# A change to a kernel

A Trainium2 kernel in Tile. Each change is traced through the code before it is run; then its result is given, and at the end why.

## The inputs

From the reference program:

~~~python
kernel_name = 'mk_recurrent_d2_jaxref_r8_4ca49e'
~~~

The reference program's inputs, by name, type and shape:

~~~text
L0_attn_x: float32 [2, 1024, 256]
L0_attn_W_Q: float32 [256, 256]
L0_attn_W_K: float32 [128, 256]
L0_attn_W_V: float32 [128, 256]
L0_attn_W_O: float32 [256, 256]
L0_ffn_lut: float32 [16]
L0_ffn_gate_idx: int32 [688, 256]
L0_ffn_up_idx: int32 [688, 256]
L0_ffn_down_idx: int32 [256, 688]
L1_attn_Wx: float32 [256, 256]
L1_attn_Ww: float32 [256, 256]
L1_attn_bw: float32 [256]
L1_attn_Wk: float32 [256, 256]
L1_attn_Wv: float32 [256, 256]
L1_attn_Wr: float32 [256, 256]
L1_attn_Wout: float32 [256, 256]
L1_attn_gamma: float32 [256]
L1_attn_beta: float32 [256]
L1_ffn_gate_w: float32 [8, 256]
L1_ffn_expert_gate: float32 [8, 176, 256]
L1_ffn_expert_up: float32 [8, 176, 256]
L1_ffn_expert_down: float32 [8, 256, 176]
L1_ffn_shared_gate: float32 [352, 256]
L1_ffn_shared_up: float32 [352, 256]
L1_ffn_shared_down: float32 [256, 352]
~~~

## The kernel

This version passes the check below. Parts that the changes do not touch are left out, as marked.

~~~python
import math
from contextlib import ExitStack
import numpy as np
import concourse.bass as bass
import concourse.tile as tile
from concourse import mybir
from concourse.bass import ts
from concourse._compat import with_exitstack
F32 = mybir.dt.float32
I32 = mybir.dt.int32
AF = mybir.ActivationFunctionType
ALU = mybir.AluOpType
AX = mybir.AxisListType
P = 128
B = 2
S = 1024
NT = B * S
NTC = NT // P
CPB = S // P
E = 256
KC = E // P
NBLK = NT // 512
BC = 512 // P
EPS = 1e-5
HD = 16
KV = 8
SLOT = 32
NQT = 4
HS = 24
INTER = 688
LUT = 16
F0 = [(i * P, min(P, INTER - i * P)) for i in range((INTER + P - 1) // P)]
NF0 = len(F0)
NLEV = 7
NE = 8
EI = 176
EXP_CH = NE * EI
SH_CH = 2 * EI
MOE_CH = EXP_CH + SH_CH
F1 = [(i * P, min(P, MOE_CH - i * P)) for i in range((MOE_CH + P - 1) // P)]
NF1 = len(F1)
NFE = EXP_CH // P
C_ID, C_SEL, C_LEV, C_ST = 0, P, 2 * P, 2 * P + 8 * P
C_PRIO = C_ST + P
C_ALL = C_PRIO + NE
@with_exitstack
def two_layer_kernel(
    ctx: ExitStack,
    tc: tile.TileContext,
    x_d,
    wqkv_d,
    wo_d,
    rope_d,
    lut_d,
    idx_d,
    w1_d,
    gb_d,
# ... lines 58 to 66 left out
):
    nc = tc.nc
    pers = ctx.enter_context(tc.tile_pool(name="pers", bufs=1))
    big = ctx.enter_context(tc.tile_pool(name="big", bufs=3, space=bass.MemoryType.PSUM))
    acc = ctx.enter_context(tc.tile_pool(name="acc", bufs=2, space=bass.MemoryType.PSUM))
    def bank2(name):
        return big.tile([P, 2, 512], F32, tag="big", name=name)
    def bank1(name):
        return acc.tile([P, 512], F32, tag="acc", name=name)
    xs = pers.tile([P, NTC, E], F32, name="xs")
    x_v = x_d.rearrange("(c p) e -> p c e", p=P)
    for n in range(NBLK):
        nc.sync.dma_start(xs[:, ts(n, BC), :], x_v[:, ts(n, BC), :])
    cst = pers.tile([P, C_ALL], F32, name="cst")
    nc.gpsimd.dma_start(cst, cst_d)
    ident = cst[:, C_ID : C_ID + P]
    densel = cst[:, C_SEL : C_SEL + P]
    levels = cst[:, C_LEV : C_LEV + 8 * P]
    after = cst[:, C_ST : C_ST + P]
    prio = cst[:, C_PRIO : C_PRIO + NE]
    epst = pers.tile([P, 1], F32, name="epst")
    nc.vector.memset(epst, EPS)
    onet = pers.tile([P, 1], F32, name="onet")
    nc.vector.memset(onet, 1.0)
    xnT = pers.tile([P, KC, NT], F32, name="xnT")
    s_sb = pers.tile([P, NTC, E], F32, name="s_sb")
    small = ctx.enter_context(tc.tile_pool(name="small", bufs=2))
    def row_stats(mv, src, name):
        st = small.tile([P, 6], F32, tag="bst", name=f"bst_{name}", bufs=4)
        nc.vector.bn_stats(st, src)
        nc.vector.bn_aggr(mv, st)
    def inv_std(mv, n, name):
        sd = small.tile([P, NTC], F32, tag="sd", name=f"sd_{name}")
        nc.scalar.activation(sd[:, :n], mv[:, :n, 1], AF.Sqrt, bias=epst)
        rstd = small.tile([P, NTC], F32, tag="rstd", name=f"rstd_{name}")
        nc.vector.reciprocal(rstd[:, :n], sd[:, :n])
        return rstd
    def norm_stats(rows, name):
        mv = small.tile([P, NTC, 2], F32, tag="mv", name=f"mv_{name}")
        for k, src in enumerate(rows):
            row_stats(mv[:, k, :], src, f"{name}_{k}")
        return mv, inv_std(mv, len(rows), name)
    def normalize(out, src, mv, rstd, k):
        nc.vector.tensor_scalar(
            out, src, mv[:, k, 0:1], rstd[:, k : k + 1], ALU.subtract, ALU.mult
        )
    def transpose_block(srcs, name):
        ps = bank2(name)
        for kc in range(KC):
            for k, s in enumerate(srcs):
                nc.tensor.transpose(ps[:, kc, ts(k, P)], s[:, ts(kc, P)], ident)
        return ps
    with tc.tile_pool(name="ffw", bufs=1) as ffw:
        wlut = ffw.tile([P, 2 * KC * INTER + NF0 * E], F32, name="wlut")
        wg0 = wlut[:, 0 : KC * INTER].rearrange("p (k f) -> p k f", k=KC)
        wu0 = wlut[:, KC * INTER : 2 * KC * INTER].rearrange("p (k f) -> p k f", k=KC)
        wd0 = wlut[:, 2 * KC * INTER :].rearrange("p (k f) -> p k f", k=NF0)
        with tc.tile_pool(name="att", bufs=1) as att, tc.tile_pool(
            name="att2", bufs=2
        ) as att2:
            wqkv = att.tile([P, KC, 512], F32, name="wqkv")
            nc.scalar.dma_start(wqkv, wqkv_d)
            rope = att.tile([P, 2, CPB, 8], F32, name="rope")
            nc.scalar.dma_start(rope, rope_d)
            lut = att.tile([P, LUT], F32, name="lut")
            nc.gpsimd.dma_start(lut, lut_d)
            wo = att.tile([P, NQT, E], F32, name="wo")
            nc.gpsimd.dma_start(wo, wo_d)
            for n in range(NBLK):
                tcs = list(range(n * BC, (n + 1) * BC))
                mv, rstd = norm_stats([xs[:, t, :] for t in tcs], f"a{n}")
                rows = []
                for k, t in enumerate(tcs):
                    xn = att2.tile([P, E], F32, tag="xn", name=f"xn0_{t}", bufs=4)
                    normalize(xn, xs[:, t, :], mv, rstd, k)
                    rows.append(xn)
                ps = transpose_block(rows, f"xnTp_{n}")
                nc.scalar.copy(xnT[:, :, ts(n, 512)], ps)
            LSTEP = wlut.shape[1] // 16
            codes = {}
            def decode(piece, j):
                at = slice(piece * LSTEP, (piece + 1) * LSTEP)
                if j == 0:
                    codes[piece] = att2.tile([P, LSTEP], I32, tag="idx", name=f"idx_{piece}")
                    nc.sync.dma_start(codes[piece], idx_d[:, at])
                dst = wlut[:, at]
                if j:
                    dst = att2.tile([P, LSTEP], F32, tag="pick", name=f"pick_{piece}_{j}")
                nc.vector.tensor_scalar(
                    dst, codes[piece], float(j), lut[:, j : j + 1], ALU.is_equal, ALU.mult
                )
                if j:
                    nc.gpsimd.tensor_tensor(wlut[:, at], wlut[:, at], dst, ALU.add)
            vpad = att.tile([P, NTC, KV, SLOT], F32, name="vpad")
            nc.gpsimd.memset(vpad, 0.0)
            nc.gpsimd.memset(vpad[:, :, :, HD : HD + 1], 1.0)
            knat = []
            for k in range(2):
                kn = att.tile([P, KV, SLOT], F32, name=f"knat{k}")
                nc.gpsimd.memset(kn, 0.0)
                nc.gpsimd.memset(kn[:, :, HD : HD + 1], -1.0)
                knat.append(kn)
            def prepare(b):
                qn = att2.tile([P, CPB, 2 * KV, SLOT], F32, tag="qn", name=f"qn_{b}")
                nc.gpsimd.memset(qn, 0.0)
                kT = att2.tile([P, 2, S], F32, tag="kT", name=f"kT_{b}")
                for c in range(CPB):
                    t = b * CPB + c
                    ps = bank1(f"qkv_{t}")
                    for kc in range(KC):
                        nc.tensor.matmul(
                            ps,
                            xnT[:, kc, ts(t, P)],
                            wqkv[:, kc, :],
                            start=(kc == 0),
                            stop=(kc == KC - 1),
                        )
                    nc.scalar.copy(
                        vpad[:, t, :, 0:HD],
                        ps[:, 384:512].rearrange("p (k d) -> p k d", d=HD),
                    )
                    qk = ps[:, 0:384].rearrange("p (h d) -> p h d", d=8)
                    cs = att2.tile([P, 2, HS, 8], F32, tag="cs", name=f"cs_{t}")
                    sn = att2.tile([P, 2, HS, 8], F32, tag="sn", name=f"sn_{t}")
                    for dst, which in ((cs, 0), (sn, 1)):
                        nc.vector.tensor_tensor(
                            dst.rearrange("p a h d -> p (a h) d"),
                            qk,
                            rope[:, which, c : c + 1, :].to_broadcast([P, 2 * HS, 8]),
                            ALU.mult,
                        )
                    kn = knat[c % 2]
                    for dst, hs in (
                        (qn[:, c, :, :], slice(0, 2 * KV)),
                        (kn, slice(2 * KV, HS)),
                    ):
                        nc.gpsimd.tensor_tensor(
                            dst[:, :, 0:8], cs[:, 0, hs, :], sn[:, 1, hs, :], ALU.subtract
                        )
                        nc.gpsimd.tensor_tensor(
                            dst[:, :, 8:16], cs[:, 1, hs, :], sn[:, 0, hs, :], ALU.add
                        )
                    pk = bank1(f"kTp_{t}")
                    for j in range(2):
                        nc.tensor.transpose(pk[:, ts(j, P)], kn[:, ts(j, 4), :], ident)
                    nc.scalar.copy(
                        kT[:, :, ts(c, P)], pk[:, 0:256].rearrange("p (j s) -> p j s", j=2)
                    )
                return qn, kT
            groups = [(b, T) for b in range(B) for T in range(NQT)]
            qns, kTs, ctxs = {}, {}, {}
            def turn_queries(g, tag):
                b, T = groups[g]
                ps = bank2(f"{tag}p_{g}")
                for c in range(CPB):
                    nc.tensor.transpose(
                        ps[:, c // 4, ts(c % 4, P)], qns[b][:, c, ts(T, 4), :], ident
                    )
                qT = att2.tile([P, 2, 512], F32, tag=tag, name=f"{tag}_{g}")
                nc.scalar.copy(qT, ps)
                return qT
            def find_max(g, qT, u):
                b, T = groups[g]
                c, i = divmod(u, 4)
                at = slice(SLOT * i, SLOT * (i + 1))
                ps = bank2(f"mx_{g}_{u}")
                for h in range(2):
                    nc.tensor.matmul(
                        ps[:, h, :],
                        qT[at, c // 4, ts(c % 4, P)],
                        kTs[b][at, T // 2, ts(h, 512)],
                        start=True,
                        stop=True,
                    )
                nc.vector.tensor_reduce(
                    qns[b][:, c, 4 * T + i, HD : HD + 1], ps, AX.XY, ALU.max
                )
            def weigh(g, qT, u):
                b, T = groups[g]
                h, c, pair = u // 16, (u // 2) % 8, u % 2
                ps = bank2(f"sc_{g}_{u}")
                for k in range(2):
                    i = 2 * pair + k
                    at = slice(SLOT * i, SLOT * (i + 1))
                    nc.tensor.matmul(
                        ps[:, k, :],
                        kTs[b][at, T // 2, ts(c, P)],
                        qT[at, h, :],
                        start=True,
                        stop=True,
                    )
                e = att2.tile([P, 2, 512], F32, tag="e", name=f"e_{g}_{u}")
                nc.scalar.activation(e, ps, AF.Exp, scale=1.0 / math.sqrt(E))
                return e
            def gather(g, u, e, cx):
                b, T = groups[g]
                c, pair = (u // 2) % 8, u % 2
                for k in range(2):
                    i = 2 * pair + k
                    nc.tensor.matmul(
                        cx[SLOT * i : SLOT * (i + 1), :],
                        vpad[:, b * CPB + c, 4 * (T // 2) + i, :],
                        e[:, k, :],
                        start=(c == 0),
                        stop=(c == CPB - 1),
                    )
            def finish(g, h, cx):
                b, T = groups[g]
                cs = att2.tile([P, 512], F32, tag="cxs", name=f"cxs_{g}_{h}", bufs=1)
                nc.vector.tensor_copy(cs, cx)
                pd = bank1(f"den_{g}_{h}")
                nc.tensor.matmul(pd, densel, cs, start=True, stop=True)
                rd = att2.tile([P, 512], F32, tag="rd", name=f"rd_{g}_{h}", bufs=1)
                nc.vector.reciprocal(rd, pd)
                nc.gpsimd.tensor_tensor(ctxs[b][:, T, ts(h, 512)], cs, rd, ALU.mult)
            def project(b):
                for c in range(CPB):
                    t = b * CPB + c
                    ps = bank1(f"so_{t}")
                    for T in range(NQT):
                        nc.tensor.matmul(
                            ps[:, 0:E],
                            ctxs[b][:, T, ts(c, P)],
                            wo[:, T, :],
                            start=(T == 0),
                            stop=(T == NQT - 1),
                        )
                    nc.scalar.copy(s_sb[:, t, :], ps[:, 0:E])
            qns[0], kTs[0] = prepare(0)
            before = turn_queries(0, "qTa")
            for u in range(32):
                find_max(0, before, u)
            qns[1], kTs[1] = prepare(1)
            for g in range(len(groups)):
                b, T = groups[g]
                if T == 0:
                    ctxs[b] = att.tile([P, NQT, S], F32, tag="ctx", name=f"ctx_{b}")
                qT = turn_queries(g, "qTb")
                ahead = g + 1 < len(groups)
                if ahead:
                    before = turn_queries(g + 1, "qTa")
                last = None
                cx = None
                for u in range(32):
                    e = weigh(g, qT, u)
                    if ahead:
                        find_max(g + 1, before, u)
                    if last is not None:
                        gather(g, u - 1, last, cx)
                        if u == 16:
                            finish(g, 0, cx)
                    if u % 16 == 0:
                        cx = bank1(f"cx_{g}_{u // 16}")
                    last = e
                    decode(2 * g + u // 16, u % 16)
                gather(g, 31, last, cx)
                finish(g, 1, cx)
                if T == NQT - 1:
                    project(b)
        with tc.tile_pool(name="ff0", bufs=2) as ff0:
            for n in range(NBLK):
                hT = ff0.tile([P, NF0, 512], F32, tag="hT", name=f"h0_{n}")
                for f, (lo, sz) in enumerate(F0):
                    ps = bank2(f"gu0_{n}_{f}")
                    for which, w in ((0, wg0), (1, wu0)):
                        for kc in range(KC):
                            nc.tensor.matmul(
                                ps[:sz, which, :],
                                w[:, kc, lo : lo + sz],
                                xnT[:, kc, ts(n, 512)],
                                start=(kc == 0),
                                stop=(kc == KC - 1),
                            )
                    sg = ff0.tile([P, 512], F32, tag="sg", name=f"sg0_{n}_{f}")
                    nc.scalar.activation(sg[:sz], ps[:sz, 0, :], AF.Silu)
                    nc.vector.tensor_tensor(hT[:sz, f, :], sg[:sz], ps[:sz, 1, :], ALU.mult)
                for k in range(BC):
                    t = n * BC + k
# ... lines 345 to 353 left out
                    g = ff0.tile([P, E], F32, tag="g", name=f"g0_{t}")
                    nc.scalar.activation(g, po[:, 0:E], AF.Silu)
                    sgt = ff0.tile([P, E], F32, tag="sgt", name=f"sgt0_{t}")
                    nc.gpsimd.tensor_tensor(sgt, s_sb[:, t, :], g, ALU.mult)
                    nc.gpsimd.tensor_tensor(xs[:, t, :], xs[:, t, :], sgt, ALU.add)
    moe = ctx.enter_context(tc.tile_pool(name="moe", bufs=1))
    wg1 = moe.tile([P, KC, MOE_CH], F32, name="wg1")
    wu1 = moe.tile([P, KC, MOE_CH], F32, name="wu1")
    esel = moe.tile([NE, EXP_CH], F32, name="esel")
    comb = moe.tile([P, NTC, NE], F32, name="comb")
    with tc.tile_pool(name="rec", bufs=1) as rec, tc.tile_pool(name="rec2", bufs=2) as rec2:
        gate = rec.tile([P, KC, NE], F32, name="gate")
        nc.sync.dma_start(gate, gate_d)
        gb = rec.tile([P, 2, KC], F32, name="gb")
        nc.sync.dma_start(gb, gb_d)
        w1 = rec.tile([P, KC, 6, E], F32, name="w1")
        nc.sync.dma_start(w1, w1_d)
        bw = rec.tile([P, E], F32, name="bw")
        nc.sync.dma_start(bw, bw_d)
        msk = rec.tile([P, NLEV, P], I32, name="msk")
# ... lines 374 to 377 left out
        def normed(t, name):
            xn = rec2.tile([P, E], F32, tag="xn", name=name, bufs=4)
            normalize(xn, xs[:, t, :], mva, ra, t)
            return xn
        mva, ra = norm_stats([xs[:, t, :] for t in range(NTC)], "b")
        mvb = small.tile([P, NTC, 2], F32, tag="mvb", name="mvb", bufs=1)
# ... lines 384 to 401 left out
        RS = [P, NTC, NE]
        def wide(ap):
            return ap.unsqueeze(2).to_broadcast(RS)
        def rt(name, shape=RS):
            return rec.tile(shape, F32, name=name)
# ... lines 407 to 416 left out
        tops, hots = [], []
# ... lines 418 to 437 left out
        def block(n):
            rows, tcs = [], list(range(n * BC, (n + 1) * BC))
            for t in tcs:
                xn = normed(t, f"xn1b_{t}")
                x2 = rec2.tile([P, E], F32, tag="x2", name=f"x2_{t}", bufs=4)
# ... lines 443 to 445 left out
            x2T = rec.tile([P, KC, 512], F32, tag="x2T", name=f"x2T_{n}")
            for kc in range(KC):
# ... lines 448 to 454 left out
                )
            def project_T(which, name):
                pp = bank2(name)
                for m in range(KC):
                    for kc in range(KC):
                        nc.tensor.matmul(
                            pp[:, m, :],
                            w1[:, kc, which, ts(m, P)],
                            x2T[:, kc, :],
                            start=(kc == 0),
                            stop=(kc == KC - 1),
                        )
                return pp
            wxT = rec.tile([P, KC, 512], F32, tag="tmp", name=f"wxT_{n}")
            nc.vector.tensor_copy(wxT, project_T(0, f"wxp_{n}"))
            rT = rec2.tile([P, KC, 512], F32, tag="rT", name=f"rT_{n}")
            nc.scalar.activation(rT, project_T(1, f"rp_{n}"), AF.Sigmoid)
            kT = rec2.tile([P, KC, 512], F32, tag="kT1", name=f"kT1_{n}")
            nc.vector.tensor_copy(kT, project_T(2, f"kp_{n}"))
            kv = rec2.tile([P, BC, 2 * E], F32, tag="kv", name=f"kv_{n}")
            z = rec2.tile([P, BC, E], F32, tag="z", name=f"z_{n}")
# ... lines 476 to 495 left out
            az = rec.tile([P, BC, E], F32, tag="tmp", name=f"az_{n}")
# ... lines 497 to 501 left out
        st, blocks = [], {}
        for b in range(B):
            s = rec.tile([P, 2, P], F32, name=f"state{b}")
            nc.gpsimd.memset(s, 0.0)
            st.append(s)
        for c in range(CPB):
            for b in range(B):
# ... lines 509 to 515 left out
                for m in range(2):
# ... lines 517 to 525 left out
                    d = rec2.tile([P, 8, P], F32, tag=f"dec{m}", name=f"d_{t}_{m}")
# ... lines 527 to 529 left out
                    k = rec2.tile([P, NLEV, P], F32, tag=f"kdec{m}", name=f"k_{t}_{m}")
# ... lines 531 to 536 left out
                    end = rec2.tile([P, 1], F32, tag=f"end{m}", name=f"end_{t}_{m}")
# ... lines 538 to 546 left out
                kend = rec2.tile([P, E], F32, tag="kend", name=f"ke_{t}")
                nc.scalar.activation(kend, pe[:, 0:E], AF.Exp, scale=-1.0)
                nc.gpsimd.tensor_tensor(kend, kend, kv[:, k4, 0:E], ALU.mult)
                w = rec2.tile([P, 2, 2, P], F32, tag="w", name=f"w_{t}")
# ... lines 551 to 595 left out
                yT = rec2.tile([P, 2, P], F32, tag="yT", name=f"yT_{t}")
# ... lines 597 to 623 left out
    with tc.tile_pool(name="ff1", bufs=2) as ff1:
        out_v = out_d.rearrange("(c p) e -> p c e", p=P)
        wd1 = ff1.tile([P, NF1, E], F32, name="wd1", bufs=1)
        nc.sync.dma_start(wd1, wd_d)
        for n in range(NBLK):
            combT = ff1.tile([NE, 512], F32, tag="combT", name=f"combT_{n}")
# ... lines 630 to 635 left out
            hT = ff1.tile([P, NF1, 512], F32, tag="hT1", name=f"h1_{n}")
            for f, (lo, sz) in enumerate(F1):
# ... lines 638 to 647 left out
                sg = ff1.tile([P, 512], F32, tag="sg1", name=f"sg1_{n}_{f}")
# ... lines 649 to 660 left out
            for k in range(BC):
# ... lines 662 to 671 left out
                g = ff1.tile([P, E], F32, tag="g1", name=f"g1_{t}")
                nc.scalar.activation(g, po[:, 0:E], AF.Silu)
                nc.gpsimd.tensor_tensor(g, s_sb[:, t, :], g, ALU.mult)
                o = ff1.tile([P, E], F32, tag="o", name=f"o_{t}")
                nc.gpsimd.tensor_tensor(o, xs[:, t, :], g, ALU.add)
                nc.sync.dma_start(out_v[:, t, :], o)
def _chunks(w, n):
    return np.ascontiguousarray(w.reshape((n, P) + w.shape[1:]).swapaxes(0, 1))
def _qkv_rows():
    q = np.empty((2, 2 * KV, 8), np.int64)
    k = np.empty((2, KV, 8), np.int64)
    for half in range(2):
# ... lines 684 to 692 left out
    return q, k, v
def _constants():
    f = np.float32
    pos = np.arange(S, dtype=f)
    freq = f(1.0) / np.power(f(10000.0), np.arange(0, 8, dtype=f) * f(2.0) / f(HD))
    ang = (pos[:, None] * freq[None, :]).astype(f)
    rope = np.stack([_chunks(np.cos(ang).astype(f), CPB), _chunks(np.sin(ang).astype(f), CPB)], 1)
# ... lines 700 to 715 left out
    cst[:, C_PRIO:] = np.arange(NE, 0, -1)
    esel = np.zeros((NE, EXP_CH), f)
    esel[np.arange(EXP_CH) // EI, np.arange(EXP_CH)] = 1.0
    return rope, cst, esel, msk
def _arrays(i):
    rq, rk, rv = _qkv_rows()
    wq, wk, wv = i["L0_attn_W_Q"], i["L0_attn_W_K"], i["L0_attn_W_V"]
    qk = np.concatenate([wq[rq], wk[rk]], axis=1).reshape(384, E)
    wqkv = np.concatenate([qk, wv[rv].reshape(P, E)], axis=0).T
    wo = np.zeros((P, NQT, E), np.float32)
    for T in range(NQT):
        for s in range(4):
            head = (4 * (T // 2) + s) * 2 + T % 2
            wo[SLOT * s : SLOT * s + HD, T, :] = i["L0_attn_W_O"][:, head * HD : (head + 1) * HD].T
    down = np.zeros((NF0 * P, E), i["L0_ffn_down_idx"].dtype)
    down[:INTER] = i["L0_ffn_down_idx"].T
    idx = np.concatenate(
        [
            _chunks(i["L0_ffn_gate_idx"].T, KC).reshape(P, -1),
            _chunks(i["L0_ffn_up_idx"].T, KC).reshape(P, -1),
            _chunks(down, NF0).reshape(P, -1),
        ],
        axis=1,
    )
    w1 = np.stack([i[f"L1_attn_{n}"] for n in ("Wx", "Wr", "Wk", "Wv", "Ww", "Wout")], axis=1)
    gb = np.stack([i["L1_attn_gamma"].reshape(KC, P).T, i["L1_attn_beta"].reshape(KC, P).T], 1)
    def rows(experts, shared):
        return np.concatenate([i[experts].reshape(EXP_CH, E), i[shared]], axis=0).T
    wd = np.zeros((NF1 * P, E), np.float32)
    wd[:EXP_CH] = i["L1_ffn_expert_down"].transpose(0, 2, 1).reshape(EXP_CH, E)
    wd[EXP_CH:MOE_CH] = i["L1_ffn_shared_down"].T
    rope, cst, esel, msk = _constants()
    arrays = {
        "x": i["L0_attn_x"].reshape(NT, E),
# ... lines 750 to 766 left out
def kernel(**inputs):
# ... lines 768 to 771 left out
    args = [
        nc.dram_tensor(n, a.shape, mybir.dt.from_np(a.dtype), kind="ExternalInput").ap()
        for n, a in arrays.items()
    ]
    out = nc.dram_tensor("out_x", (NT, E), F32, kind="ExternalOutput").ap()
# ... lines 777 to 781 left out
~~~

## The check

Each version is built for the chip and then run in the instruction-level simulator with its race detector on. The run must end, and the outputs must be finite and agree with the reference within bounds. A version can fail by a data race, a semaphore race, a deadlock, NaN or inf, wrong values, a read of memory that it has not written, or a refusal by the build. The simulator fills memory that was never written with NaN and refuses most reads of bytes that still belong to an earlier tile. Tile gives a tile its slot at its first write; tiles of one tag take their slots in the order in which the code first writes them, while other ready work may be reordered; a deadlock over slots is found when the kernel is built.

## Change 1, to the kernel above

~~~diff
--- before.py
+++ after.py
@@ -31,6 +31,7 @@
 LUT = 16
 F0 = [(i * P, min(P, INTER - i * P)) for i in range((INTER + P - 1) // P)]
 NF0 = len(F0)
+WLUT = 2 * KC * INTER + NF0 * E
 NLEV = 7
 NE = 8
 EI = 176
@@ -43,6 +44,307 @@
 C_ID, C_SEL, C_LEV, C_ST = 0, P, 2 * P, 2 * P + 8 * P
 C_PRIO = C_ST + P
 C_ALL = C_PRIO + NE
+def attention(nc, tc, xs, xnT, s_sb, wlut, ident, epst, wqkv_d, rope_d, lut_d, idx_d, wo_d):
+    with ExitStack() as st:
+        att = st.enter_context(tc.tile_pool(name="att", bufs=1))
+        att2 = st.enter_context(tc.tile_pool(name="att2", bufs=2))
+        psum = bass.MemoryType.PSUM
+        one = st.enter_context(tc.tile_pool(name="one", bufs=3, space=psum))
+        two = st.enter_context(tc.tile_pool(name="two", bufs=2, space=psum))
+        ctxp = st.enter_context(tc.tile_pool(name="ctxp", bufs=1, space=psum))
+        st.enter_context(tc.manual_schedule())
+        def bank(name):
+            return one.tile([P, 512], F32, tag="one", name=name)
+        wqkv = att.tile([P, KC, 512], F32, name="wqkv")
+        nc.scalar.dma_start(wqkv, wqkv_d)
+        rope = att.tile([P, 2, CPB, 8], F32, name="rope")
+        nc.scalar.dma_start(rope, rope_d)
+        lut = att.tile([P, LUT], F32, name="lut")
+        nc.gpsimd.dma_start(lut, lut_d)
+        wo = att.tile([P, KC, E], F32, name="wo")
+        nc.gpsimd.dma_start(wo, wo_d)
+        knat = []
+        for k in range(2):
+            kn = att.tile([P, KV, SLOT], F32, name=f"knat{k}")
+            nc.gpsimd.memset(kn, 0.0)
+            nc.gpsimd.memset(kn[:, :, HD : HD + 1], -1.0)
+            knat.append(kn)
+        qns, kTs = [], []
+        for b in range(B):
+            qns.append(att.tile([P, NQT, CPB, 4, SLOT], F32, name=f"qn{b}"))
+            kTs.append(att.tile([P, 2, S], F32, name=f"kT{b}"))
+        vpad = att.tile([P, NTC, KV, SLOT], F32, name="vpad")
+        nc.gpsimd.memset(qns[0], 0.0)
+        nc.gpsimd.memset(vpad[:, 0:CPB], 0.0)
+        nc.gpsimd.memset(vpad[:, 0:CPB, :, HD : HD + 1], 1.0)
+        nc.gpsimd.memset(qns[1], 0.0)
+        nc.gpsimd.memset(vpad[:, CPB:NTC], 0.0)
+        nc.gpsimd.memset(vpad[:, CPB:NTC, :, HD : HD + 1], 1.0)
+        mvs, rstds = [], []
+        def stats(b):
+            mv = att.tile([P, CPB, 2], F32, name=f"mv_a{b}")
+            for c in range(CPB):
+                bst = att2.tile([P, 6], F32, tag="bst", name=f"bst_a{b}_{c}", bufs=4)
+                nc.vector.bn_stats(bst, xs[:, b * CPB + c, :])
+                nc.vector.bn_aggr(mv[:, c, :], bst)
+            rstd = att.tile([P, CPB], F32, name=f"rstd_a{b}")
+            nc.scalar.activation(rstd, mv[:, :, 1], AF.Sqrt, bias=epst)
+            nc.vector.reciprocal(rstd, rstd)
+            mvs.append(mv)
+            rstds.append(rstd)
+        xns, rots = {}, {}
+        def norm(b, c):
+            t = b * CPB + c
+            xn = att2.tile([P, E], F32, tag="xn", name=f"xn0_{t}", bufs=4)
+            nc.vector.tensor_scalar(
+                xn, xs[:, t, :], mvs[b][:, c, 0:1], rstds[b][:, c : c + 1], ALU.subtract, ALU.mult
+            )
+            xns[t] = xn
+        def turn_x(b, c):
+            t = b * CPB + c
+            ps = bank(f"xnTp_{t}")
+            for kc in range(KC):
+                for k in range(2):
+                    nc.tensor.transpose(
+                        ps[:, (2 * kc + k) * P : (2 * kc + k + 1) * P], xns[t + k][:, ts(kc, P)], ident
+                    )
+            nc.scalar.copy(
+                xnT[:, :, t * P : (t + 2) * P], ps.rearrange("p (k s) -> p k s", k=KC)
+            )
+        def qkv(b, c):
+            t = b * CPB + c
+            ps = bank(f"qkv_{t}")
+            for kc in range(KC):
+                nc.tensor.matmul(
+                    ps, xnT[:, kc, ts(t, P)], wqkv[:, kc, :], start=(kc == 0), stop=(kc == KC - 1)
+                )
+            qk = ps[:, 0:384].rearrange("p (h d) -> p h d", d=8)
+            cs = att2.tile([P, 2, HS, 8], F32, tag="cs", name=f"cs_{t}", bufs=1)
+            sn = att2.tile([P, 2, HS, 8], F32, tag="sn", name=f"sn_{t}", bufs=1)
+            for dst, which in ((cs, 0), (sn, 1)):
+                nc.vector.tensor_tensor(
+                    dst.rearrange("p a h d -> p (a h) d"),
+                    qk,
+                    rope[:, which, c : c + 1, :].to_broadcast([P, 2 * HS, 8]),
+                    ALU.mult,
+                )
+            nc.scalar.copy(
+                vpad[:, t, :, 0:HD], ps[:, 384:512].rearrange("p (k d) -> p k d", d=HD)
+            )
+            kn = knat[c % 2]
+            for dst, hs in (
+                (kn, slice(2 * KV, HS)),
+                (qns[b][:, :, c], slice(0, 2 * KV)),
+            ):
+                def heads(a):
+                    return a if dst is kn else a.rearrange("p (t i) d -> p t i d", i=4)
+                nc.gpsimd.tensor_tensor(
+                    dst[..., 0:8], heads(cs[:, 0, hs, :]), heads(sn[:, 1, hs, :]), ALU.subtract
+                )
+                nc.gpsimd.tensor_tensor(
+                    dst[..., 8:16], heads(cs[:, 1, hs, :]), heads(sn[:, 0, hs, :]), ALU.add
+                )
+        def turn_k(b, c):
+            pk = bank(f"kTp_{b}_{c}")
+            pkv = pk.rearrange("p (j k s) -> p j k s", j=2, k=2)
+            for j in range(2):
+                for k in range(2):
+                    nc.tensor.transpose(
+                        pkv[:, j, k, :], knat[(c + k) % 2][:, ts(j, 4), :], ident
+                    )
+            nc.scalar.copy(
+                kTs[b][:, :, c * P : (c + 2) * P], pk.rearrange("p (j s) -> p j s", j=2)
+            )
+        LSTEP = WLUT // 8
+        codes = {}
+        def decode(piece, j):
+            at = slice(piece * LSTEP, (piece + 1) * LSTEP)
+            if j == 0:
+                codes[piece] = att2.tile([P, LSTEP], I32, tag="idx", name=f"idx_{piece}")
+                nc.sync.dma_start(codes[piece], idx_d[:, at])
+            dst = wlut[:, at]
+            if j:
+                dst = att2.tile([P, LSTEP], F32, tag="pick", name=f"pick_{piece}_{j}")
+            nc.vector.tensor_scalar(
+                dst, codes[piece], float(j), lut[:, j : j + 1], ALU.is_equal, ALU.mult
+            )
+            if j:
+                nc.gpsimd.tensor_tensor(wlut[:, at], wlut[:, at], dst, ALU.add)
+        GROUPS = B * NQT
+        UNITS = 16 * GROUPS
+        qTs, tops, es, cxs, cts, ctxs = {}, {}, {}, {}, {}, {}
+        def turn_q(g, h, tag):
+            b, T = divmod(g, NQT)
+            ps = bank(f"{tag}p_{g}_{h}")
+            for c in range(BC):
+                nc.tensor.transpose(ps[:, ts(c, P)], qns[b][:, T, BC * h + c], ident)
+            qT = att2.tile([P, 512], F32, tag=tag, name=f"{tag}_{g}_{h}")
+            nc.scalar.copy(qT, ps)
+            qTs[tag, g, h] = qT
+        def largest(n, pair):
+            g, u = divmod(n, 16)
+            b, T = divmod(g, NQT)
+            c, half = divmod(u, 2)
+            if half == 0 and pair == 0:
+                tops[g, c] = att2.tile([P, 2, 4], F32, tag="top", name=f"top_{g}_{c}", bufs=4)
+            ps = two.tile([P, 2, 512], F32, tag="two", name=f"mx_{n}_{pair}")
+            qT = qTs["qTa", g, c // BC]
+            for k in range(2):
+                i = 2 * pair + k
+                at = slice(SLOT * i, SLOT * (i + 1))
+                nc.tensor.matmul(
+                    ps[:, k, :],
+                    qT[at, ts(c % BC, P)],
+                    kTs[b][at, T // 2, ts(half, 512)],
+                    start=True,
+                    stop=True,
+                )
+            nc.vector.tensor_reduce(
+                tops[g, c][:, half, ts(pair, 2)], ps, AX.X, ALU.max
+            )
+            if half == 1 and pair == 1:
+                top = tops.pop((g, c))
+                nc.vector.tensor_tensor(
+                    qns[b][:, T, c, :, HD], top[:, 0, :], top[:, 1, :], ALU.max
+                )
+        def weigh(n, i):
+            g, u = divmod(n, 16)
+            b, T = divmod(g, NQT)
+            h, c = divmod(u, 8)
+            at = slice(SLOT * i, SLOT * (i + 1))
+            ps = bank(f"sc_{n}_{i}")
+            nc.tensor.matmul(
+                ps, kTs[b][at, T // 2, ts(c, P)], qTs["qTb", g, h][at, :], start=True, stop=True
+            )
+            e = att2.tile([P, 512], F32, tag="e", name=f"e_{n}_{i}", bufs=14)
+            nc.scalar.activation(e, ps, AF.Exp, scale=1.0 / math.sqrt(E))
+            es[n, i] = e
+        def gather(n):
+            if n < 0:
+                return
+            g, u = divmod(n, 16)
+            b, T = divmod(g, NQT)
+            h, c = divmod(u, 8)
+            if c == 0:
+                cxs[g, h] = ctxp.tile([P, 512], F32, tag="cx", name=f"cx_{g}_{h}")
+            for i in range(4):
+                nc.tensor.matmul(
+                    cxs[g, h][SLOT * i : SLOT * (i + 1), :],
+                    vpad[:, b * CPB + c, 4 * (T // 2) + i, :],
+                    es.pop((n, i)),
+                    start=(c == 0),
+                    stop=(c == CPB - 1),
+                )
+            if c == CPB - 1:
+                ct = att2.tile([P, 512], F32, tag="ct", name=f"ct_{g}_{h}", bufs=1)
+                nc.scalar.copy(ct, cxs.pop((g, h)))
+                cts[g, h] = ct
+        def divide(g, h):
+            b, T = divmod(g, NQT)
+            if b not in ctxs:
+                ctxs[b] = att.tile([P, CPB, E], F32, tag="ctx", name=f"ctx_{b}")
+            ps = bank(f"ctp_{g}_{h}")
+            ct = cts.pop((g, h))
+            for c in range(BC):
+                nc.tensor.transpose(ps[:, ts(c, P)], ct[:, ts(c, P)], ident)
+            psv = ps.rearrange("p (c i d) -> p c i d", c=BC, i=4)
+            rd = att2.tile([P, BC, 4, 1], F32, tag="rd", name=f"rd_{g}_{h}")
+            nc.vector.reciprocal(rd, psv[:, :, :, HD : HD + 1])
+            nc.vector.tensor_tensor(
+                ctxs[b][:, ts(h, BC), ts(T, 4 * HD)].rearrange("p c (i d) -> p c i d", i=4),
+                psv[:, :, :, 0:HD],
+                rd.to_broadcast([P, BC, 4, HD]),
+                ALU.mult,
+            )
+        def project(b, c):
+            t = b * CPB + c
+            ps = bank(f"cTp_{t}")
+            for kc in range(KC):
+                nc.tensor.transpose(ps[:, ts(kc, P)], ctxs[b][:, c, ts(kc, P)], ident)
+            cT = att2.tile([P, KC, P], F32, tag="cT", name=f"cT_{t}")
+            nc.scalar.copy(cT, ps[:, 0:E].rearrange("p (k s) -> p k s", k=KC))
+            po = bank(f"so_{t}")
+            for kc in range(KC):
+                nc.tensor.matmul(
+                    po[:, 0:E], cT[:, kc, :], wo[:, kc, :], start=(kc == 0), stop=(kc == KC - 1)
+                )
+            nc.scalar.copy(s_sb[:, t, :], po[:, 0:E])
+        AHEAD = 12
+        stats(0)
+        for c in range(0, CPB + 4, 2):
+            if c < CPB:
+                norm(0, c)
+                norm(0, c + 1)
+                turn_x(0, c)
+            if 2 <= c < CPB + 2:
+                qkv(0, c - 2)
+                qkv(0, c - 1)
+            if c >= 4:
+                turn_k(0, c - 4)
+        stats(1)
+        fill = []
+        for c in range(0, CPB, 2):
+            fill += [
+                lambda c=c: (norm(1, c), norm(1, c + 1)),
+                lambda c=c: turn_x(1, c),
+                lambda c=c: qkv(1, c),
+                lambda c=c: qkv(1, c + 1),
+                None,
+                lambda c=c: turn_k(1, c),
+            ]
+        decodes = [(piece, j) for piece in range(8) for j in range(LUT)]
+        turn_q(0, 0, "qTa")
+        turn_q(0, 1, "qTa")
+        for n in range(AHEAD):
+            largest(n, 0)
+            largest(n, 1)
+            if n == AHEAD - 2:
+                turn_q(0, 0, "qTb")
+        for n in range(0, UNITS + 2, 2):
+            on = n < UNITS
+            a, m = n, n + AHEAD
+            ahead = m < UNITS
+            def top(k, pair):
+                if ahead:
+                    largest(m + k, pair)
+            def wt(k, i):
+                if on:
+                    weigh(a + k, i)
+            wt(0, 3)
+            top(0, 0)
+            wt(1, 2)
+            wt(1, 3)
+            top(1, 0)
+            for _ in range(3 if n % 4 else 2):
+                if decodes and on:
+                    decode(*decodes.pop(0))
+            wt(0, 2)
+            wt(1, 0)
+            if (n + 2) % 8 == 0 and n + 2 < UNITS:
+                turn_q((n + 2) // 16, (n + 2) // 8 % 2, "qTb")
+            if (m + 2) % 8 == 0 and m + 2 < UNITS:
+                turn_q((m + 2) // 16, (m + 2) // 8 % 2, "qTa")
+            wt(1, 1)
+            top(0, 1)
+            gather(a - 2)
+            wt(0, 0)
+            top(1, 1)
+            wt(0, 1)
+            gather(a - 1)
+            if fill:
+                f = fill.pop(0)
+                if f:
+                    f()
+            done = a - 2
+            if done > 0 and done % 8 == 0:
+                g, h = divmod(done // 8 - 1, 2)
+                fill.insert(0, lambda g=g, h=h: divide(g, h))
+                if h == 1 and g % NQT == NQT - 1:
+                    fill += [lambda b=g // NQT, c=c: project(b, c) for c in range(CPB)]
+        divide(GROUPS - 1, 1) if cts else None
+        for f in fill:
+            if f:
+                f()
 @with_exitstack
 def two_layer_kernel(
     ctx: ExitStack,
@@ -67,8 +369,6 @@
 ):
     nc = tc.nc
     pers = ctx.enter_context(tc.tile_pool(name="pers", bufs=1))
-    big = ctx.enter_context(tc.tile_pool(name="big", bufs=3, space=bass.MemoryType.PSUM))
-    acc = ctx.enter_context(tc.tile_pool(name="acc", bufs=2, space=bass.MemoryType.PSUM))
     def bank2(name):
         return big.tile([P, 2, 512], F32, tag="big", name=name)
     def bank1(name):
@@ -117,212 +417,15 @@
                 nc.tensor.transpose(ps[:, kc, ts(k, P)], s[:, ts(kc, P)], ident)
         return ps
     with tc.tile_pool(name="ffw", bufs=1) as ffw:
-        wlut = ffw.tile([P, 2 * KC * INTER + NF0 * E], F32, name="wlut")
+        wlut = ffw.tile([P, WLUT], F32, name="wlut")
         wg0 = wlut[:, 0 : KC * INTER].rearrange("p (k f) -> p k f", k=KC)
         wu0 = wlut[:, KC * INTER : 2 * KC * INTER].rearrange("p (k f) -> p k f", k=KC)
         wd0 = wlut[:, 2 * KC * INTER :].rearrange("p (k f) -> p k f", k=NF0)
-        with tc.tile_pool(name="att", bufs=1) as att, tc.tile_pool(
-            name="att2", bufs=2
-        ) as att2:
-            wqkv = att.tile([P, KC, 512], F32, name="wqkv")
-            nc.scalar.dma_start(wqkv, wqkv_d)
-            rope = att.tile([P, 2, CPB, 8], F32, name="rope")
-            nc.scalar.dma_start(rope, rope_d)
-            lut = att.tile([P, LUT], F32, name="lut")
-            nc.gpsimd.dma_start(lut, lut_d)
-            wo = att.tile([P, NQT, E], F32, name="wo")
-            nc.gpsimd.dma_start(wo, wo_d)
-            for n in range(NBLK):
-                tcs = list(range(n * BC, (n + 1) * BC))
-                mv, rstd = norm_stats([xs[:, t, :] for t in tcs], f"a{n}")
-                rows = []
-                for k, t in enumerate(tcs):
-                    xn = att2.tile([P, E], F32, tag="xn", name=f"xn0_{t}", bufs=4)
-                    normalize(xn, xs[:, t, :], mv, rstd, k)
-                    rows.append(xn)
-                ps = transpose_block(rows, f"xnTp_{n}")
-                nc.scalar.copy(xnT[:, :, ts(n, 512)], ps)
-            LSTEP = wlut.shape[1] // 16
-            codes = {}
-            def decode(piece, j):
-                at = slice(piece * LSTEP, (piece + 1) * LSTEP)
-                if j == 0:
-                    codes[piece] = att2.tile([P, LSTEP], I32, tag="idx", name=f"idx_{piece}")
-                    nc.sync.dma_start(codes[piece], idx_d[:, at])
-                dst = wlut[:, at]
-                if j:
-                    dst = att2.tile([P, LSTEP], F32, tag="pick", name=f"pick_{piece}_{j}")
-                nc.vector.tensor_scalar(
-                    dst, codes[piece], float(j), lut[:, j : j + 1], ALU.is_equal, ALU.mult
-                )
-                if j:
-                    nc.gpsimd.tensor_tensor(wlut[:, at], wlut[:, at], dst, ALU.add)
-            vpad = att.tile([P, NTC, KV, SLOT], F32, name="vpad")
-            nc.gpsimd.memset(vpad, 0.0)
-            nc.gpsimd.memset(vpad[:, :, :, HD : HD + 1], 1.0)
-            knat = []
-            for k in range(2):
-                kn = att.tile([P, KV, SLOT], F32, name=f"knat{k}")
-                nc.gpsimd.memset(kn, 0.0)
-                nc.gpsimd.memset(kn[:, :, HD : HD + 1], -1.0)
-                knat.append(kn)
-            def prepare(b):
-                qn = att2.tile([P, CPB, 2 * KV, SLOT], F32, tag="qn", name=f"qn_{b}")
-                nc.gpsimd.memset(qn, 0.0)
-                kT = att2.tile([P, 2, S], F32, tag="kT", name=f"kT_{b}")
-                for c in range(CPB):
-                    t = b * CPB + c
-                    ps = bank1(f"qkv_{t}")
-                    for kc in range(KC):
-                        nc.tensor.matmul(
-                            ps,
-                            xnT[:, kc, ts(t, P)],
-                            wqkv[:, kc, :],
-                            start=(kc == 0),
-                            stop=(kc == KC - 1),
-                        )
-                    nc.scalar.copy(
-                        vpad[:, t, :, 0:HD],
-                        ps[:, 384:512].rearrange("p (k d) -> p k d", d=HD),
-                    )
-                    qk = ps[:, 0:384].rearrange("p (h d) -> p h d", d=8)
-                    cs = att2.tile([P, 2, HS, 8], F32, tag="cs", name=f"cs_{t}")
-                    sn = att2.tile([P, 2, HS, 8], F32, tag="sn", name=f"sn_{t}")
-                    for dst, which in ((cs, 0), (sn, 1)):
-                        nc.vector.tensor_tensor(
-                            dst.rearrange("p a h d -> p (a h) d"),
-                            qk,
-                            rope[:, which, c : c + 1, :].to_broadcast([P, 2 * HS, 8]),
-                            ALU.mult,
-                        )
-                    kn = knat[c % 2]
-                    for dst, hs in (
-                        (qn[:, c, :, :], slice(0, 2 * KV)),
-                        (kn, slice(2 * KV, HS)),
-                    ):
-                        nc.gpsimd.tensor_tensor(
-                            dst[:, :, 0:8], cs[:, 0, hs, :], sn[:, 1, hs, :], ALU.subtract
-                        )
-                        nc.gpsimd.tensor_tensor(
-                            dst[:, :, 8:16], cs[:, 1, hs, :], sn[:, 0, hs, :], ALU.add
-                        )
-                    pk = bank1(f"kTp_{t}")
-                    for j in range(2):
-                        nc.tensor.transpose(pk[:, ts(j, P)], kn[:, ts(j, 4), :], ident)
-                    nc.scalar.copy(
-                        kT[:, :, ts(c, P)], pk[:, 0:256].rearrange("p (j s) -> p j s", j=2)
-                    )
-                return qn, kT
-            groups = [(b, T) for b in range(B) for T in range(NQT)]
-            qns, kTs, ctxs = {}, {}, {}
-            def turn_queries(g, tag):
-                b, T = groups[g]
-                ps = bank2(f"{tag}p_{g}")
-                for c in range(CPB):
-                    nc.tensor.transpose(
-                        ps[:, c // 4, ts(c % 4, P)], qns[b][:, c, ts(T, 4), :], ident
-                    )
-                qT = att2.tile([P, 2, 512], F32, tag=tag, name=f"{tag}_{g}")
-                nc.scalar.copy(qT, ps)
-                return qT
-            def find_max(g, qT, u):
-                b, T = groups[g]
-                c, i = divmod(u, 4)
-                at = slice(SLOT * i, SLOT * (i + 1))
-                ps = bank2(f"mx_{g}_{u}")
-                for h in range(2):
-                    nc.tensor.matmul(
-                        ps[:, h, :],
-                        qT[at, c // 4, ts(c % 4, P)],
-                        kTs[b][at, T // 2, ts(h, 512)],
-                        start=True,
-                        stop=True,
-                    )
-                nc.vector.tensor_reduce(
-                    qns[b][:, c, 4 * T + i, HD : HD + 1], ps, AX.XY, ALU.max
-                )
-            def weigh(g, qT, u):
-                b, T = groups[g]
-                h, c, pair = u // 16, (u // 2) % 8, u % 2
-                ps = bank2(f"sc_{g}_{u}")
-                for k in range(2):
-                    i = 2 * pair + k
-                    at = slice(SLOT * i, SLOT * (i + 1))
-                    nc.tensor.matmul(
-                        ps[:, k, :],
-                        kTs[b][at, T // 2, ts(c, P)],
-                        qT[at, h, :],
-                        start=True,
-                        stop=True,
-                    )
-                e = att2.tile([P, 2, 512], F32, tag="e", name=f"e_{g}_{u}")
-                nc.scalar.activation(e, ps, AF.Exp, scale=1.0 / math.sqrt(E))
-                return e
-            def gather(g, u, e, cx):
-                b, T = groups[g]
-                c, pair = (u // 2) % 8, u % 2
-                for k in range(2):
-                    i = 2 * pair + k
-                    nc.tensor.matmul(
-                        cx[SLOT * i : SLOT * (i + 1), :],
-                        vpad[:, b * CPB + c, 4 * (T // 2) + i, :],
-                        e[:, k, :],
-                        start=(c == 0),
-                        stop=(c == CPB - 1),
-                    )
-            def finish(g, h, cx):
-                b, T = groups[g]
-                cs = att2.tile([P, 512], F32, tag="cxs", name=f"cxs_{g}_{h}", bufs=1)
-                nc.vector.tensor_copy(cs, cx)
-                pd = bank1(f"den_{g}_{h}")
-                nc.tensor.matmul(pd, densel, cs, start=True, stop=True)
-                rd = att2.tile([P, 512], F32, tag="rd", name=f"rd_{g}_{h}", bufs=1)
-                nc.vector.reciprocal(rd, pd)
-                nc.gpsimd.tensor_tensor(ctxs[b][:, T, ts(h, 512)], cs, rd, ALU.mult)
-            def project(b):
-                for c in range(CPB):
-                    t = b * CPB + c
-                    ps = bank1(f"so_{t}")
-                    for T in range(NQT):
-                        nc.tensor.matmul(
-                            ps[:, 0:E],
-                            ctxs[b][:, T, ts(c, P)],
-                            wo[:, T, :],
-                            start=(T == 0),
-                            stop=(T == NQT - 1),
-                        )
-                    nc.scalar.copy(s_sb[:, t, :], ps[:, 0:E])
-            qns[0], kTs[0] = prepare(0)
-            before = turn_queries(0, "qTa")
-            for u in range(32):
-                find_max(0, before, u)
-            qns[1], kTs[1] = prepare(1)
-            for g in range(len(groups)):
-                b, T = groups[g]
-                if T == 0:
-                    ctxs[b] = att.tile([P, NQT, S], F32, tag="ctx", name=f"ctx_{b}")
-                qT = turn_queries(g, "qTb")
-                ahead = g + 1 < len(groups)
-                if ahead:
-                    before = turn_queries(g + 1, "qTa")
-                last = None
-                cx = None
-                for u in range(32):
-                    e = weigh(g, qT, u)
-                    if ahead:
-                        find_max(g + 1, before, u)
-                    if last is not None:
-                        gather(g, u - 1, last, cx)
-                        if u == 16:
-                            finish(g, 0, cx)
-                    if u % 16 == 0:
-                        cx = bank1(f"cx_{g}_{u // 16}")
-                    last = e
-                    decode(2 * g + u // 16, u % 16)
-                gather(g, 31, last, cx)
-                finish(g, 1, cx)
-                if T == NQT - 1:
-                    project(b)
+        attention(
+            nc, tc, xs, xnT, s_sb, wlut, ident, epst, wqkv_d, rope_d, lut_d, idx_d, wo_d
+        )
+        big = ctx.enter_context(tc.tile_pool(name="big", bufs=3, space=bass.MemoryType.PSUM))
+        acc = ctx.enter_context(tc.tile_pool(name="acc", bufs=2, space=bass.MemoryType.PSUM))
         with tc.tile_pool(name="ff0", bufs=2) as ff0:
             for n in range(NBLK):
                 hT = ff0.tile([P, NF0, 512], F32, tag="hT", name=f"h0_{n}")
@@ -722,11 +825,10 @@
     wq, wk, wv = i["L0_attn_W_Q"], i["L0_attn_W_K"], i["L0_attn_W_V"]
     qk = np.concatenate([wq[rq], wk[rk]], axis=1).reshape(384, E)
     wqkv = np.concatenate([qk, wv[rv].reshape(P, E)], axis=0).T
-    wo = np.zeros((P, NQT, E), np.float32)
-    for T in range(NQT):
-        for s in range(4):
-            head = (4 * (T // 2) + s) * 2 + T % 2
-            wo[SLOT * s : SLOT * s + HD, T, :] = i["L0_attn_W_O"][:, head * HD : (head + 1) * HD].T
+    rows = [
+        ((4 * (T // 2) + s) * 2 + T % 2) * HD + d for T in range(NQT) for s in range(4) for d in range(HD)
+    ]
+    wo = _chunks(i["L0_attn_W_O"][:, rows].T, KC)
     down = np.zeros((NF0 * P, E), i["L0_ffn_down_idx"].dtype)
     down[:INTER] = i["L0_ffn_down_idx"].T
     idx = np.concatenate(
~~~

### Trace

1. Hunks in order.
 - `WLUT` is the constant 4288.
 - New `attention` replaces the inline block. PSUM tags are "one" (3 slots), "two" (2 slots of two banks) and "cx" (1). SBUF tags in `att` have one slot, including "ctx". In `att2`, `e` has 14 slots, `xn` 4, `cs`/`sn`/`ct` 1, `top` 4, the rest 2.
 - It enters `tc.manual_schedule()`, keeps two `knat` buffers, and drives work from a `fill` list.
 - `big` and `acc` now open after the call.
 - The `_arrays` hunk packs `wo` as [128, 2, 256] with a `rows` list.

2. PSUM: 3 + 2·2 + 1 = 8 banks inside `attention`. Its stack closes before `big` (3·2) and `acc` (2) open, again 8. `bank1` and `bank2` look up their pools when called, and the printed calls come after the opening. Closed.

3. SBUF in bytes.
 - `pers`: 3·16384 + 5664 + 64 = 54880. Printed `small` tags: 128+128+128+256+128 = 768. `wlut`: 17152.
 - `att`: 4096+512+64+2048+2048+32768+16384+16384+128+64+8192 = 82688.
 - `att2`: bst 128, xn 4096, cs and sn 3072, idx and pick 8576, qTa and qTb 8192, top 128, e 28672, ct 2048, rd 128, cT 2048, total 57088.
 - Sum: 212576. The Trainium skill's SBUF page gives about 208 KiB usable, 212992. It fits by a few hundred bytes, unless left-out `small` tags exceed that.

4. `wo`: `rows` has 4·4·16 = 256 entries in order (T, s, d). `divide` writes `ts(T, 4 * HD)` split as (i, d), the same order. `_chunks` gives two chunks of 128. The later `def rows` rebinds the name after use. Closed.

5. Decode: 8 pieces of 536 columns, 128 calls. Over 64 iterations, 32·2 + 32·3 = 160 calls are allowed, so all run, in order j = 0 to 15. Closed.

6. Do 14 `e` slots suffice? At an iteration's start 8 tiles live from the previous pair. Six `wt` calls make 14. `gather(a - 2)` frees 4, two more make 12, and `gather(a - 1)` leaves 8. Slots come from a free pool, so the peak of exactly 14 closes it.

7. qTa and qTb: `turn_q(1, 0, "qTa")` falls at n=2, when units 0 to 7 are finished with qTa(0,0). qTb(1,0) at n=14 needs maxima through unit 23, and units through 25 are done. qTb(0,1) at n=6 needs maxima through 15, done. Both rotations hold.

8. Bank and tile positions: each K=32 product in `weigh` writes its own bank. The two in `largest` write separate banks through `ps[:, k, :]`. `gather` puts four groups in one bank on different quadrants. The PSUM page puts the cleared region at bank × quadrant, so each start at c=0 clears only its own group. The DVE reads at most one PSUM tensor in `divide`, and `rd` is in SBUF. GpSimd operands are all SBUF. Closed.

9. Does `turn_k(0, 0)` see chunk 0? The prologue at c=2 runs `qkv(0,0)` and `qkv(0,1)`. At c=4 it runs `qkv(0, c - 2)` and `qkv(0, c - 1)`, chunks 2 and 3, and only then `turn_k(0, c - 4)`. `kn = knat[c % 2]` means chunk 2 has overwritten `knat[0]` and chunk 3 `knat[1]`. So key columns 0 to 255 receive chunks 2 and 3. At c=6, columns 256 to 511 receive 4 and 5; at c=8, columns 512 to 767 receive 6 and 7; at c=10 no `qkv` runs, and the last columns again receive 6 and 7. Tile orders these as written. This is a certain value fault for batch 0.

10. Are batch 1's keys ready? `fill` starts with 24 entries e0 to e23, six per chunk pair, with `turn_k(1, 6)` as e23. Pops: n=0..10 take e0..e5. A divide inserted at n=10 is popped at n=12, and others at 20, 28, 36, 44. So n=50 takes e20, n=52 a divide, n=54 e21, n=56 the None, n=58 e23. At n=52, m=64 and `top(1, 0)` runs unit 65: g=4, b=1, half=1. It reads `kTs[b][at, T // 2, ts(half, 512)]`, columns 512 to 1023. Columns 768 to 1023 are written only by e23 at n=58, and `kT1` has no memset. This is a read of unwritten bytes, met in the run.

11. Slot "ctx": `ctxs[b] = att.tile([P, CPB, E], F32, tag="ctx", ...)` in a pool with `bufs=1`. Batches 0 and 1 share one slot. Are all batch 0 readers issued before batch 1's first write?
 - n=66: done=64 and divmod(7,2) gives g=3, h=1. `divide(3,1)` goes in front, and eight `project(0, c)` are appended.
 - n=68 pops `divide(3,1)`; n=70, 72, 74 pop `project(0,0)`, `(0,1)`, `(0,2)`.
 - n=74, after its pop: done=72, g=4, h=0, so `fill.insert(0, ...)` places `divide(4,0)` before `project(0,3)`.
 - n=76 pops `divide(4,0)`. b=1 is not in `ctxs`, so ctx_1 is created and its `tensor_tensor` is its first write.

12. What would that write wait for? The slot frees when every accessor of ctx_0 is done. `project(0,3)` to `project(0,7)` still transpose `ctxs[b][:, c, ...]`, and are emitted from n=78 on. Under `manual_schedule`, taken as keeping written order, Vector stands at the ctx_1 write. The next `largest` products fill both "two" slots and await Vector's `tensor_reduce`. TensorE then stands at a third `largest` product, in front of the transposes of `project(0,3)`. Vector waits on TensorE's later transposes and TensorE waits on Vector. The cycle is closed, and a second ctx slot does not exist.

13. Other one-slot tags: `ct` is copied at a half's end and consumed by its divide about two iterations later, before the next half ends. `cx` is copied by ScalarE inside the last `gather`, before its next first write. `top`, with 4 slots, is popped in `top(1, 1)`. These close.

14. Weighing: three faults stand. The wrong keys show only at comparison. The unwritten key columns show during simulation. The slot cycle on "ctx" is found when the kernel is built, ahead of both. It depends on `manual_schedule` holding the written order, which its name and the hand-interleaved calls indicate. The forecast is a deadlock over the ctx slot, with the unwritten read as the next candidate.

Verdict before the run: it deadlocks (chance of passing: 2 in 100).

### Result

The version deadlocked.

~~~text
DeadlockException: Deadlock detected!
Tile ctx_1_3423 (needed by I-3431, InstTensorTensor from kernel.py::253) is waiting for a slot of tag 'ctx' of pool 'att' (bufs=1); all of that tag's slots are held by ctx_0_979.
Tile mx_90_1_3481 (needed by I-3482, InstMatmult from kernel.py::195) is waiting for a slot of tag 'two' of pool 'two' (bufs=2); all of that tag's slots are held by mx_90_0_3437, mx_91_0_3449.
If the tiles on a line above must be live at the same time, raise bufs= for their tag or give some of them another tag.
  line 879, in kernel: with tile.TileContext(nc) as tc:
~~~

## Trying a fix

Steps 11 and 12: `ctx_1_3423` waits for `ctx_0_979`; `mx_90_1_3481` waits behind `mx_90_0_3437` and `mx_91_0_3449`. `s_sb` can hold both contexts without extra space. Steps 9 and 10 need earlier key turns. Also, `done` ends at 126, so batch 1 is never projected.

~~~diff
--- before.py
+++ after.py
@@ -243,5 +243,5 @@
             b, T = divmod(g, NQT)
             if b not in ctxs:
-                ctxs[b] = att.tile([P, CPB, E], F32, tag="ctx", name=f"ctx_{b}")
+                ctxs[b] = s_sb[:, b * CPB : (b + 1) * CPB, :]
             ps = bank(f"ctp_{g}_{h}")
             ct = cts.pop((g, h))
@@ -277,9 +277,9 @@
                 norm(0, c + 1)
                 turn_x(0, c)
+            if c >= 4:
+                turn_k(0, c - 4)
             if 2 <= c < CPB + 2:
                 qkv(0, c - 2)
                 qkv(0, c - 1)
-            if c >= 4:
-                turn_k(0, c - 4)
         stats(1)
         fill = []
@@ -290,5 +290,4 @@
                 lambda c=c: qkv(1, c),
                 lambda c=c: qkv(1, c + 1),
-                None,
                 lambda c=c: turn_k(1, c),
             ]
@@ -343,4 +342,5 @@
                     fill += [lambda b=g // NQT, c=c: project(b, c) for c in range(CPB)]
         divide(GROUPS - 1, 1) if cts else None
+        fill += [lambda c=c: project(B - 1, c) for c in range(CPB)]
         for f in fill:
             if f:
~~~

No ctx slot remains, and 8192 bytes are freed. Each projection transposes its chunk of `s_sb` before overwriting it, an order Tile tracks. Keys are turned before `knat` is reused; the last batch 1 turn comes at n=48, ahead of its use at n=52. Batch 1 is projected after its last divide. The remaining risks are the left-out lines and the manual schedule's hand-over to the later pools; a pass is likely. Chance of passing: 85 in 100.

The patched version passed the check.

The run confirms that the patched version builds and agrees with the reference; it was not run on a chip. The patch cures the slot cycle by placing the contexts in `s_sb`. It gives up the `None` trip between `qkv(1, c + 1)` and `turn_k(1, c)`. Writing the batch 0 projections ahead of `divide(4, 0)` is another way to mend the cycle. No hunk was tested alone.

## Why change 1 failed

Tile gives a tile its slot at the first write and frees it only after the last use of the tile before. With one slot, every use of the old tile must be written before the new tile's first write, or the engines' written order can close a cycle. Before the change `project(b)` ran whole at `T == NQT - 1`, ahead of the next batch's first `finish`, so one ctx slot was enough.

Three further faults have their own rules. A reused buffer such as `knat` must be read before it is written again, since Tile keeps the written order of the accesses to it and does not restore lost values. Key columns must be written before a product reads them. Work appended to `fill` when `done` reaches a given count is lost if the loop ends before that count: `done == 128` would need n=130. That loss would leave batch 1's rows of `s_sb` unwritten.

On a chip. The build stops while the instructions are being ordered, so no program exists and nothing reaches a chip.

The trace in hindsight. The forecast of the trace was right, and steps 11 and 12 decided it. Step 1 is false in "the rest 2": tag `bst` in `att2` has `bufs=4`, which step 3 counts correctly as 128 bytes. Step 12 rested on a reading of `manual_schedule` as keeping written order; the message fits it. The space sum of step 3 was 212576 bytes; this build did not stop for space.

Steps 9 and 10 named two further faults. No run showed either, because the build stopped first; both follow from the code. The patched version has neither: `turn_k(0, c - 4)` now stands before the `qkv` calls that reuse `knat`, and the last `turn_k(1, 6)` runs at n=48, before n=52. The trace missed a fault, so "three faults stand" in step 14 is one short. The failing version never calls `project(1, c)`; the patched version appends those calls to `fill` after the last divide. That fault too was found in the code and not shown by a run.

To carry over. When deferred work in a manually ordered kernel goes through a queue, list the trips at which the last reader of the old tile and the first writer of the new tile of a one-slot tag are emitted, then check which engine queues stand between them. Check also that the loop reaches the trip at which the last work is appended, or that code after the loop appends it.
